# Graph layer: edge-message aggregation, per-graph attention, feed-forward and layer normalisation

A Trainium2 kernel in Tile, and a series of changes to it. Each change is traced through the code, then its result is given.

The kernel walks 128 blocks of 1024 edges: GpSimd gathers source rows into `xs`, TensorE forms edge features in the `pe` PSUM tiles, VectorE and ScalarE make `msg`, and one-hot matmuls sum the messages into windows that `edge_place` adds to `xT`. Between blocks a `Work` scheduler emits pieces of `attention_front`, `attention_back` and `dense` for sixteen 512-node chunks, each released by flags such as `front`, `scores`, `dense` and `done`. TensorE runs in code order under `manual_schedule`, as VectorE and ScalarE do before block 26, while tile slots and tracked dependencies order the rest. From block 104 a modelled clock `t` picks what is emitted next, and `edge_messages` is queued behind the instructions in `newest`. A general path under `tc.If(wide > 0)` serves destinations that do not fit the windows.

## The inputs

The reference program's inputs, by name, type and shape:

~~~text
x: float32 [8192, 256]
src: int32 [131072]
dst: int32 [131072]
edge_attr_64: float32 [131072, 64]
L0_gnn_w_e: float32 [64, 256]
L0_gnn_b_e: float32 [256]
L0_gnn_w1: float32 [256, 256]
L0_gnn_b1: float32 [256]
L0_gnn_w2: float32 [256, 256]
L0_gnn_b2: float32 [256]
L0_gnn_bn1_g: float32 [256]
L0_gnn_bn1_b: float32 [256]
L0_gnn_in_w: float32 [768, 256]
L0_gnn_in_b: float32 [768]
L0_gnn_out_w: float32 [256, 256]
L0_gnn_out_b: float32 [256]
L0_gnn_bn2_g: float32 [256]
L0_gnn_bn2_b: float32 [256]
L0_gnn_m_w1: float32 [256, 512]
L0_gnn_m_b1: float32 [512]
L0_gnn_m_w2: float32 [512, 256]
L0_gnn_m_b2: float32 [256]
L0_gnn_bn3_g: float32 [256]
L0_gnn_bn3_b: float32 [256]
~~~

## The kernel

This version passes the check below.

~~~python
from contextlib import ExitStack
import concourse.bass as bass
import concourse.tile as tile
from concourse import mybir
from concourse.bass import ds
from concourse.masks import make_identity
from concourse._compat import with_exitstack
FP = mybir.dt.float32
I32 = mybir.dt.int32
AF = mybir.ActivationFunctionType
ALU = mybir.AluOpType
AX = mybir.AxisListType
PSUM = bass.MemoryType.PSUM
DRAM = bass.MemoryType.DRAM
PE = mybir.EngineType.PE
P = 128
N, C, E, ED, H, NPG = 8192, 256, 131072, 64, 4, 32
DH = C // H
KC = C // P
BE = 1024
NB = E // BE
NH = 4
WN = P // NH
TJ = BE // NH // P
TB = NH * TJ
QR = 32
EQ = P // QR
NPB = N // NB
WB = 160
WL = 48
CH = 512
NCH = N // CH
BPC = NB // NCH
TN = CH // P
GT = P // NPG
NX = 20
ND = 2
NV = 26
TAIL = 104
AGG_ROWS = N + 2 * P
TE = 8
RS = 1.0 / (1.0 + 1e-5) ** 0.5
LN_EPS = 1e-5
REST = -1.0
VECS = ["b1", "b2", "bn1_g", "bn1_b", "in_b", "out_b", "bn2_g", "bn2_b", "m_b1", "m_b2", "bn3_g", "bn3_b"]
@with_exitstack
def gnn_kernel(ctx: ExitStack, tc: tile.TileContext, x, src, dst, edge_attr, w, out):
    nc = tc.nc
    const = ctx.enter_context(tc.tile_pool(name="const", bufs=1))
    dram = ctx.enter_context(tc.tile_pool(name="dram", bufs=1, space=DRAM))
    srcd = const.tile([P, ND * NH, TJ], I32, name="srcd")
    for b in range(ND):
        for m in range(EQ):
            (nc.sync, nc.scalar)[m % 2].dma_start(
                srcd[m * QR : (m + 1) * QR, b * NH : (b + 1) * NH, :],
                src[b * BE : (b + 1) * BE].rearrange("(h r m j) -> m r h j", h=NH, r=QR, m=EQ)[m],
            )
    ident = const.tile([P, P], FP, name="ident")
    make_identity(nc, ident)
    iota_n = const.tile([P, WB], FP, name="iota_n")
    nc.gpsimd.iota(iota_n, pattern=[[1, WB]], base=0, channel_multiplier=0, allow_small_or_imprecise_dtypes=True)
    iota_p = const.tile([P, 1], FP, name="iota_p")
    nc.gpsimd.iota(iota_p, pattern=[[0, 1]], base=0, channel_multiplier=1, allow_small_or_imprecise_dtypes=True)
    eps_t = const.tile([P, 1], FP, name="eps_t")
    nc.vector.memset(eps_t, LN_EPS)
    sel = const.tile([P, P], FP, name="sel")
    nc.vector.memset(sel, 0.0)
    for h in range(NH):
        nc.vector.memset(sel[h * QR : h * QR + 1, :], 1.0)
    xb = dram.tile([N, C], FP, name="xb")
    agg = dram.tile([AGG_ROWS, C], FP, name="agg")
    srci = const.tile([P, NB, TB], I32, name="srci")
    rel = const.tile([P, NB, TB], FP, name="rel")
    wrow = const.tile([P, NB], FP, name="wrow")
    width = const.tile([1, 1], I32, name="width")
    we = const.tile([P, ED // QR, C], FP, name="we")
    be = const.tile([P, TJ, C], FP, name="be")
    w1 = const.tile([P, KC, C], FP, name="w1")
    w2 = const.tile([P, KC, C], FP, name="w2")
    mw1 = const.tile([P, KC, 2 * C], FP, name="mw1")
    mw2 = const.tile([P, 2 * KC, C], FP, name="mw2")
    inT = const.tile([P, KC, 3 * C], FP, name="inT")
    outT = const.tile([P, KC, C], FP, name="outT")
    nrows = sum(w[v].shape[0] // P for v in VECS)
    vec = const.tile([P, nrows], FP, name="vec")
    col = {}
    r = 0
    for v in VECS:
        n = w[v].shape[0] // P
        col[v] = (r, n)
        r += n
    def v_(name, i=0, n=1):
        return vec[:, col[name][0] + i : col[name][0] + i + n]
    bd = const.tile([P, TN, H, GT, NPG], FP, name="bd")
    s1 = const.tile([P, KC], FP, name="s1")
    s2 = const.tile([P, KC], FP, name="s2")
    s3 = const.tile([P, KC], FP, name="s3")
    s12 = const.tile([P, KC], FP, name="s12")
    cA = const.tile([P, KC], FP, name="cA")
    c3 = const.tile([P, KC], FP, name="c3")
    fast = ExitStack()
    epool = fast.enter_context(tc.tile_pool(name="edge", bufs=1))
    npool = fast.enter_context(tc.tile_pool(name="node", bufs=1))
    pps = fast.enter_context(tc.tile_pool(name="fast_ps", bufs=1, space=PSUM))
    def bank():
        return pps.tile([P, CH], FP, name="at", tag="at", bufs=3)
    def bank2():
        return pps.tile([P, 2, CH], FP, name="pe", tag="pe", bufs=2)
    xs_of = {}
    def gather(b):
        xs = epool.tile([P, NH, TJ, C], FP, name="xs", tag="xs", bufs=4)
        for h in range(NH):
            for j in range(TJ):
                idx = srcd[:, b * NH + h, j : j + 1] if b < ND else srci[:, b, h * TJ + j : h * TJ + j + 1]
                nc.gpsimd.indirect_dma_start(
                    out=xs[:, h, j, :],
                    out_offset=None,
                    in_=x if b < NX else xb[:, :],
                    in_offset=bass.IndirectOffsetOnAxis(ap=idx, axis=0),
                )
        xs_of[b] = xs
    ea_of = {}
    def load_edges(b):
        ea = ea_of[b] = epool.tile([P, BE // P * ED], FP, name="ea", tag="ea", bufs=2)
        nc.sync.dma_start(ea, edge_attr[b * BE : (b + 1) * BE, :].rearrange("(p q) d -> p (q d)", p=P))
    gather(0)
    load_edges(0)
    gather(1)
    load_edges(1)
    eaT_of = {}
    def edge_transpose(b):
        ea = ea_of.pop(b)
        eaT = eaT_of[b] = epool.tile([P, TJ * ED // QR, EQ, QR], FP, name="eaT", tag="eaT", bufs=2)
        nc.vector.transpose(eaT, ea.rearrange("p (m t d) -> p t m d", m=EQ, d=QR))
    with tc.tile_pool(name="setup", bufs=1) as sp:
        srci_r = npool.tile([P, BE], I32, name="srci_r", tag="y")
        dsti_r = npool.tile([P, BE], I32, name="dsti_r", tag="h1")
        nc.sync.dma_start(srci_r, src.rearrange("(s e) -> s e", s=NB))
        nc.sync.dma_start(dsti_r, dst.rearrange("(s e) -> s e", s=NB))
        for h in range(NH):
            nc.scalar.dma_start(we[h * QR : (h + 1) * QR], w["w_e"].rearrange("(i d) c -> d i c", d=QR))
        nc.scalar.dma_start(be, w["b_e"][None, None, :].to_broadcast([P, TJ, C]))
        in_r = npool.tile([P, 3 * KC, C], FP, name="in_r", tag="m1")
        out_r = npool.tile([P, KC, C], FP, name="out_r", tag="vn")
        nc.scalar.dma_start(in_r, w["in_w"].rearrange("(o p) c -> p o c", p=P))
        vec_r = npool.tile([nrows, P], FP, name="vec_r", tag="pr")
        for v in VECS:
            r, n = col[v]
            nc.sync.dma_start(vec_r[r : r + n, :], w[v].rearrange("(r p) -> r p", p=P))
        nc.scalar.dma_start(out_r, w["out_w"].rearrange("(o p) c -> p o c", p=P))
        for b in range(2):
            edge_transpose(b)
            load_edges(b + 2)
        srcf = npool.tile([P, NH * TJ, EQ, QR], FP, name="srcf", tag="zT")
        for h in range(NH):
            nc.vector.tensor_copy(
                srcf[:, h * TJ : (h + 1) * TJ],
                srci_r[:, h * BE // NH : (h + 1) * BE // NH].rearrange("s (r m j) -> s j m r", r=QR, m=EQ),
            )
        for h in range(NH):
            ps = bank()[:, : TJ * NB].rearrange("p (j s) -> p j s", j=TJ)
            for j in range(TJ):
                nc.tensor.transpose(ps[:, j, :], srcf[:, h * TJ + j].rearrange("s m r -> s (m r)"), ident)
            nc.vector.tensor_copy(srci[:, :, h * TJ : (h + 1) * TJ].rearrange("p s j -> p j s"), ps)
        nc.vector.memset(bd, 0.0)
        def turned(rows, cols, no):
            for o in range(no):
                ps = bank()[:, : KC * P].rearrange("p (k n) -> p k n", k=KC)
                for k in range(KC):
                    nc.tensor.transpose(ps[:, k, :], rows[:, o, k * P : (k + 1) * P], ident)
                nc.scalar.copy(cols[:, :, o * P : (o + 1) * P], ps)
        turned(in_r, inT, 3 * KC)
        ps = bank()[:, :nrows]
        nc.tensor.transpose(ps, vec_r, ident[:nrows, :nrows])
        nc.vector.tensor_copy(vec, ps)
        for s, g in ((s1, "bn1_g"), (s2, "bn2_g"), (s3, "bn3_g")):
            nc.vector.tensor_scalar(s, v_(g, 0, KC), RS, None, ALU.mult)
        nc.vector.tensor_add(s12, s1, s2)
        t1 = sp.tile([P, KC], FP, name="t1")
        t2 = sp.tile([P, KC], FP, name="t2")
        nc.vector.tensor_mul(t1, s1, v_("b2", 0, KC))
        nc.vector.tensor_mul(t2, s2, v_("out_b", 0, KC))
        nc.vector.tensor_add(t1, t1, v_("bn1_b", 0, KC))
        nc.vector.tensor_add(t2, t2, v_("bn2_b", 0, KC))
        nc.vector.tensor_add(cA, t1, t2)
        t3 = sp.tile([P, KC], FP, name="t3")
        nc.vector.tensor_mul(t3, s3, v_("m_b2", 0, KC))
        nc.vector.tensor_add(c3, t3, v_("bn3_b", 0, KC))
        turned(out_r, outT, KC)
        dstf = npool.tile([P, NH * TJ, EQ, QR], FP, name="dstf", tag="oT")
        for h in range(NH):
            nc.vector.tensor_copy(
                dstf[:, h * TJ : (h + 1) * TJ],
                dsti_r[:, h * BE // NH : (h + 1) * BE // NH].rearrange("s (r m j) -> s j m r", r=QR, m=EQ),
            )
        dst3 = dstf.rearrange("s (h j) m r -> s h (j m r)", j=TJ)
        lo = sp.tile([P, NH], FP, name="lo")
        hi = sp.tile([P, NH], FP, name="hi")
        nc.vector.tensor_reduce(lo, dst3, AX.X, ALU.min)
        nc.vector.tensor_reduce(hi, dst3, AX.X, ALU.max)
        nc.vector.tensor_sub(dst3, dst3, lo[:, :, None].to_broadcast([P, NH, BE // NH]))
        for h in range(NH):
            ps = bank()[:, : TJ * NB].rearrange("p (j s) -> p j s", j=TJ)
            for j in range(TJ):
                nc.tensor.transpose(ps[:, j, :], dstf[:, h * TJ + j].rearrange("s m r -> s (m r)"), ident)
            nc.vector.tensor_copy(rel[:, :, h * TJ : (h + 1) * TJ].rearrange("p s j -> p j s"), ps)
        base = sp.tile([P, 1], FP, name="base")
        nc.vector.tensor_scalar(base, iota_p, float(NPB), float(-WL), ALU.mult, ALU.add)
        over = sp.tile([P, 3, NH], FP, name="over")
        nc.vector.tensor_sub(over[:, 0, :], hi, lo)
        nc.vector.tensor_scalar(over[:, 0, :], over[:, 0, :], float(WN - 1), None, ALU.subtract)
        nc.vector.tensor_scalar(lo, lo, base, None, ALU.subtract)
        nc.vector.tensor_scalar(over[:, 1, :], lo, -1.0, None, ALU.mult)
        nc.vector.tensor_scalar(over[:, 2, :], hi, base, float(WB - 1), ALU.subtract, ALU.subtract)
        worst = sp.tile([P, 1], FP, name="worst")
        nc.vector.tensor_reduce(worst, over.rearrange("p a h -> p (a h)"), AX.X, ALU.max)
        lo2 = npool.tile([P, NH, WN], FP, name="lo2", tag="qk")
        nc.vector.tensor_copy(lo2, lo[:, :, None].to_broadcast([P, NH, WN]))
        iota_w = sp.tile([P, 1], FP, name="iota_w")
        nc.vector.tensor_copy(iota_w, iota_p)
        for h in range(1, NH):
            step = sp.tile([P, 1], FP, name="step", tag="step", bufs=2)
            nc.vector.tensor_scalar(step, iota_p, float(h * WN), float(-WN), ALU.is_ge, ALU.mult)
            nc.vector.tensor_add(iota_w, iota_w, step)
        ps = bank()[:, : 2 * NB].rearrange("p (i s) -> p i s", i=2)
        nc.tensor.transpose(ps[:, 0, :], lo2.rearrange("p h n -> p (h n)"), ident)
        nc.tensor.transpose(ps[:, 1, :], worst.to_broadcast([P, P]), ident)
        nc.vector.tensor_scalar(wrow, ps[:, 0, :], iota_w, None, ALU.add)
        widthf = sp.tile([1, 1], FP, name="widthf")
        nc.vector.tensor_reduce(widthf, ps[0:1, 1, :], AX.X, ALU.max)
        nc.vector.tensor_scalar(widthf, widthf, 0.0, None, ALU.max)
        nc.vector.tensor_copy(width, widthf)
    def attention_front(n0, st, pool, bank):
        xn = st["xn"] = pool.tile([P, TN, C], FP, name="xn", tag="xn", bufs=4)
        nc.sync.dma_start(xn, x[ds(n0, CH), :].rearrange("(t p) c -> p t c", p=P))
        yield REST
        xT = st["xT"] = pool.tile([P, KC, CH], FP, name="xT", tag="xT", bufs=4)
        hA = st["hA"] = pool.tile([P, KC, CH], FP, name="hA", tag="hA", bufs=4)
        for k in range(KC):
            ps = bank()
            for t in range(TN):
                nc.tensor.transpose(ps[:, t * P : (t + 1) * P], xn[:, t, k * P : (k + 1) * P], ident)
            nc.scalar.copy(xT[:, k, :], ps)
            nc.scalar.activation(
                hA[:, k, :], xT[:, k, :], AF.Identity, scale=s12[:, k : k + 1], bias=cA[:, k : k + 1]
            )
        yield 0.9
        qk = st["qk"] = pool.tile([P, 2 * KC, CH], FP, name="qk", tag="qk")
        for o in range(2 * KC):
            ps = bank()
            for k in range(KC):
                nc.tensor.matmul(
                    ps, inT[:, k, o * P : (o + 1) * P], xT[:, k, :], start=(k == 0), stop=(k == KC - 1)
                )
            nc.scalar.activation(qk[:, o, :], ps, AF.Identity, bias=v_("in_b", o))
            st["front"] = o == 2 * KC - 1
            yield 1.7
    def attention_back(st, pool, bank, bank2):
        xT, hA, qk = st["xT"], st["hA"], st["qk"]
        vn = pool.tile([P, TN, C], FP, name="vn", tag="vn")
        for t0 in range(0, TN, 2):
            ps = bank()
            for t in range(t0, t0 + 2):
                for k in range(KC):
                    nc.tensor.matmul(
                        ps[:, (t - t0) * C : (t - t0 + 1) * C],
                        xT[:, k, t * P : (t + 1) * P],
                        inT[:, k, 2 * C :],
                        start=(k == 0),
                        stop=(k == KC - 1),
                    )
            nc.vector.tensor_copy(vn[:, t0 : t0 + 2, :].rearrange("p t c -> p (t c)"), ps)
            st["v"] = t0 + 2 == TN
            yield 1.7
        pr = pool.tile([P, TN, H, NPG], FP, name="pr", tag="pr")
        for hh in range(H // 2):
            two = bank2()
            for t in range(TN):
                for s in range(2):
                    a = t * P
                    nc.tensor.matmul(
                        two[:, s, a : a + P],
                        qk[s * DH : (s + 1) * DH, hh, a : a + P],
                        qk[s * DH : (s + 1) * DH, KC + hh, a : a + P],
                        start=True,
                        stop=True,
                    )
            two4 = two.rearrange("p s (t k) -> p s t k", t=TN)
            for g in range(GT):
                q = slice(g * NPG, (g + 1) * NPG)
                nc.scalar.copy(pr[q, :, 2 * hh : 2 * hh + 2, :].rearrange("p t s k -> p s t k"), two4[q, :, :, q])
        st["scores"] = True
        yield 1.8
        prf = pr.rearrange("p t h k -> p (t h k)")
        pr3 = pr.rearrange("p t h k -> p (t h) k")
        mx = pool.tile([P, TN * H], FP, name="mx", tag="mx")
        nc.vector.tensor_reduce(mx, pr3, AX.X, ALU.max)
        nc.vector.tensor_sub(pr3, pr3, mx[:, :, None].to_broadcast([P, TN * H, NPG]))
        nc.scalar.activation(prf, prf, AF.Exp, scale=1.0 / DH**0.5)
        yield 0.0
        sm = pool.tile([P, TN * H], FP, name="sm", tag="sm")
        nc.vector.tensor_reduce(sm, pr3, AX.X, ALU.add)
        nc.vector.reciprocal(sm, sm)
        nc.vector.tensor_mul(pr3, pr3, sm[:, :, None].to_broadcast([P, TN * H, NPG]))
        for g in range(GT):
            q = slice(g * NPG, (g + 1) * NPG)
            nc.vector.transpose(bd[q, :, :, g, :].rearrange("p t h q -> p (t h) q"), pr3[q])
        yield REST
        oT = pool.tile([P, KC, CH], FP, name="oT", tag="oT")
        for k in range(KC):
            ps = bank()
            for t in range(TN):
                for s in range(2):
                    h = 2 * k + s
                    nc.tensor.matmul(
                        ps[s * DH : (s + 1) * DH, t * P : (t + 1) * P],
                        vn[:, t, h * DH : (h + 1) * DH],
                        bd[:, t, h].rearrange("p g q -> p (g q)"),
                        start=True,
                        stop=True,
                    )
            nc.scalar.activation(oT[:, k, :], ps, AF.Identity, bias=v_("in_b", 2 * KC + k))
        yield 1.8
        for o in range(KC):
            ps = bank()
            for k in range(KC):
                nc.tensor.matmul(
                    ps, outT[:, k, o * P : (o + 1) * P], oT[:, k, :], start=(k == 0), stop=(k == KC - 1)
                )
            nc.vector.scalar_tensor_tensor(
                hA[:, o, :], ps, s2[:, o : o + 1], hA[:, o, :], op0=ALU.mult, op1=ALU.add
            )
            st["done"] = o == KC - 1
            yield 1.7
    def dense(n0, st, pool, bank, t_a=0, t_z=TN, own=("h1", "m1", "zT", "y", "")):
        assert st["done"]
        nt = t_z - t_a
        cs, ts, part = slice(t_a * P, t_z * P), slice(t_a, t_z), nt / TN
        xn, tT, hA = st["xn"][:, ts, :], st["xT"][:, :, cs], st["hA"][:, :, cs]
        def layer(wt, nk, o, act):
            ps = bank()[:, : nt * P]
            for k in range(nk):
                nc.tensor.matmul(
                    ps, wt[:, k, o * P : (o + 1) * P], act[:, k, :], start=(k == 0), stop=(k == nk - 1)
                )
            return ps
        h1 = pool.tile([P, KC, nt * P], FP, name="h1", tag=own[0])
        for o in range(KC):
            nc.scalar.activation(h1[:, o, :], layer(w1, KC, o, tT), AF.Relu, bias=v_("b1", o))
            yield 1.7 * part
        for o in range(KC):
            nc.vector.scalar_tensor_tensor(
                hA[:, o, :], layer(w2, KC, o, h1), s1[:, o : o + 1], hA[:, o, :], op0=ALU.mult, op1=ALU.add
            )
            yield 1.7 * part
        m1 = pool.tile([P, 2 * KC, nt * P], FP, name="m1", tag=own[1])
        for o in range(2 * KC):
            nc.scalar.activation(m1[:, o, :], layer(mw1, KC, o, hA), AF.Relu, bias=v_("m_b1", o))
            yield 1.7 * part
        zT = pool.tile([P, KC, nt * P], FP, name="zT", tag=own[2])
        for o in range(KC):
            nc.scalar.activation(
                zT[:, o, :], hA[:, o, :], AF.Identity, scale=s3[:, o : o + 1], bias=c3[:, o : o + 1]
            )
        for o in range(KC):
            nc.vector.scalar_tensor_tensor(
                zT[:, o, :], layer(mw2, 2 * KC, o, m1), s3[:, o : o + 1], zT[:, o, :], op0=ALU.mult, op1=ALU.add
            )
            yield 3.4 * part
        y = pool.tile([P, nt, C], FP, name="y", tag=own[3])
        st6 = pool.tile([P, TN, 6], FP, name="st", tag="st" + own[4])
        mv = pool.tile([P, TN, 2], FP, name="mv", tag="mv" + own[4])
        for t2 in range(0, nt, 2):
            n2 = min(2, nt - t2)
            ps = bank()[:, : n2 * C].rearrange("p (t c) -> p t c", t=n2)
            for t in range(n2):
                for k in range(KC):
                    nc.tensor.transpose(
                        ps[:, t, k * P : (k + 1) * P], zT[:, k, (t2 + t) * P : (t2 + t + 1) * P], ident
                    )
            nc.vector.tensor_add(y[:, t2 : t2 + n2, :], ps, xn[:, t2 : t2 + n2, :])
        for t in range(nt):
            nc.vector.bn_stats(st6[:, t, :], y[:, t, :])
            nc.vector.bn_aggr(mv[:, t, :], st6[:, t, :])
        rstd = pool.tile([P, TN], FP, name="rstd", tag="rstd" + own[4])
        nc.scalar.activation(rstd[:, :nt], mv[:, :nt, 1], AF.Sqrt, bias=eps_t)
        st["dense"] = t_z == TN
        yield 0.9 * part
        nc.vector.reciprocal(rstd[:, :nt], rstd[:, :nt])
        for t in range(nt):
            nc.vector.tensor_scalar(
                y[:, t, :], y[:, t, :], mv[:, t, 0:1], rstd[:, t : t + 1], ALU.subtract, ALU.mult
            )
        nc.sync.dma_start(out[ds(n0 + t_a * P, nt * P), :].rearrange("(t p) c -> p t c", p=P), y)
        yield 0.0
    chunk = [{} for _ in range(NCH)]
    pe_of, msg_of, oh_of, newest = {}, {}, {}, {}
    def edge_products(b):
        eaT = eaT_of.pop(b).rearrange("p t m r -> p t (m r)")
        pes = [bank2().rearrange("p i (j c) -> p i j c", j=TJ) for _ in range(2)]
        pe_of[b, 0], pe_of[b, 2] = pes
        quarter = [slice(h * QR, (h + 1) * QR) for h in range(NH)]
        if b < NX:
            for h, rows in enumerate(quarter):
                nc.tensor.matmul(
                    pes[h // 2][:, h % 2], sel[rows, :], be[rows], start=True, stop=False, skip_group_check=True
                )
        for j in range(TJ):
            for i in range(ED // QR):
                for h, rows in enumerate(quarter):
                    nc.tensor.matmul(
                        pes[h // 2][:, h % 2, j, :], eaT[rows, j * ED // QR + i, :], we[rows, i, :],
                        start=(b >= NX and i == 0), stop=(i == 1), skip_group_check=True,
                    )
    def next_edges(b):
        if b < NB:
            edge_transpose(b)
        if b + 2 < NB:
            load_edges(b + 2)
    def edge_messages(b):
        xs = xs_of.pop(b)
        msg = msg_of[b] = epool.tile([P, NH, TJ, C], FP, name="msg", tag="msg", bufs=3)
        n = 2 if b < NB - 1 else 1
        for h in range(0, NH, 2):
            pe = pe_of.pop((b, h))
            for u in range(0, 2, n):
                hs = slice(h + u, h + u + n)
                nc.vector.tensor_add(msg[:, hs], pe[:, u : u + n], xs[:, hs])
                nc.scalar.activation(msg[:, hs], msg[:, hs], AF.Relu)
    def edge_hot(b):
        oh = oh_of[b] = epool.tile([P, TB, WN], FP, name="oh", tag="oh", bufs=2)
        nc.vector.tensor_tensor(
            oh,
            iota_n[:, None, :WN].to_broadcast([P, TB, WN]),
            rel[:, b, :, None].to_broadcast([P, TB, WN]),
            ALU.is_equal,
        )
    def edge_sums(blocks):
        pw = pps.tile([P, 2, C], FP, name="pw", tag="pw", bufs=1)
        for i, b in enumerate(blocks):
            msg, oh = msg_of.pop(b), oh_of.pop(b)
            for j in range(TJ):
                for h in range(NH):
                    nc.tensor.matmul(
                        pw[h * WN : (h + 1) * WN, i, :], oh[:, h * TJ + j, :], msg[:, h, j, :],
                        start=(j == 0), stop=(j == TJ - 1), skip_group_check=True,
                    )
        n = len(blocks)
        ws = epool.tile([P, 2, C], FP, name="ws", tag="ws", bufs=2)
        newest["ws"] = nc.scalar.copy(ws[:, :n], pw[:, :n]).ins
        oh2 = epool.tile([P, 2, WB], FP, name="oh2", tag="oh2")
        for i, b in enumerate(blocks):
            nc.vector.tensor_scalar(oh2[:, i, :], iota_n, wrow[:, b : b + 1], None, ALU.is_equal)
        return blocks, ws, oh2
    def edge_place(blocks, ws, oh2):
        l2 = pps.tile([P, KC, C], FP, name="l2", tag="pw", bufs=1)
        last = len(blocks) - 1
        for i in range(last + 1):
            for k in range(KC):
                nc.tensor.matmul(
                    l2[:, k, i * NPB : i * NPB + WB], ws[:, i, k * P : (k + 1) * P], oh2[:, i, :],
                    start=(i == 0 and k == 0), stop=(i == last), skip_group_check=True,
                )
        n = blocks[0] * NPB - WL
        end = n + last * NPB + WB
        for c in range(max(n, 0) // CH, (min(end, N) - 1) // CH + 1):
            assert chunk[c]["v"]
            a, z = max(n, c * CH), min(end, (c + 1) * CH)
            xT = chunk[c]["xT"][:, :, a - c * CH : z - c * CH]
            newest["xT"] = nc.vector.tensor_add(xT, l2[:, :, a - n : z - n], xT).ins
    xp_of = {}
    steps = [[("m1", 0, 2), ("y", 2, 1)], [("h1", 3, 1), ("zT", 4, 1)], [("m1", 5, 2), ("y", 7, 1)],
             [("h1", 8, 1), ("zT", 9, 1)], [("m1", 10, 2), ("y", 12, 1)], [("h1", 13, 1), ("zT", 14, 1)],
             [("y", 15, 1)]]
    def rows(ap, c, n):
        return ap[c * CH : (c + n) * CH, :].rearrange("(p t) c -> p t c", p=P)
    def copy_load(i):
        for tag, c, n in steps[i] if i < len(steps) else []:
            xp = xp_of[c] = npool.tile([P, n * TN, C], FP, name="xp", tag=tag)
            nc.sync.dma_start(xp, rows(x, c, n))
    def copy_store(i):
        for _, c, n in steps[i] if 0 <= i < len(steps) else []:
            xp = xp_of.pop(c)
            nc.vector.tensor_add(xp, xp, be[:, 0:1, :].to_broadcast([P, n * TN, C]))
            nc.sync.dma_start(rows(xb, c, n), xp)
    class Work:
        def __init__(self, n):
            self.streams = [[] for _ in range(n)]
            self.rest, self.turn, self.owed = [0] * n, 0, 0.0
            self.at, self.placed_at = [0.0] * n, 0.0
        def add(self, stream, ready, gen):
            self.streams[stream].append((ready, gen))
        def may(self, i):
            s = self.streams[i]
            return s and not self.rest[i] and s[0][0]()
        def run(self, us):
            self.owed += us
            n = len(self.streams)
            self.rest = [max(r - 1, 0) for r in self.rest]
            while self.owed > 0:
                turns = [i % n for i in range(self.turn, self.turn + n)]
                i = next((i for i in turns if self.may(i)), None)
                if i is None:
                    break
                t = next(self.streams[i][0][1], None)
                if t is None:
                    self.streams[i].pop(0)
                elif t == REST:
                    self.rest[i] = 2
                else:
                    self.owed -= t
                    self.turn = (i + 1) % n
            self.owed = min(self.owed, 2.0)
        def step(self, t, until):
            n = len(self.streams)
            for i in [k % n for k in range(self.turn, self.turn + n)]:
                while self.streams[i] and self.streams[i][0][0]() and t >= self.at[i]:
                    d = next(self.streams[i][0][1], None)
                    if d is None:
                        self.streams[i].pop(0)
                        self.at[i] = max(self.at[i], self.placed_at)
                    elif d == REST:
                        self.at[i] = t + 6.0
                    elif d > 0:
                        t += d
                        self.at[i], self.turn = t + 0.5, (i + 1) % n
                        return t
            later = [a for a, q in zip(self.at, self.streams) if q and q[0][0]() and a > t]
            return min([until, *later])
        def finish(self):
            while any(self.streams):
                self.run(1e9)
    BACK, FRONT, DENSE, DENSE2 = range(4)
    work = Work(4)
    PER = 5.1
    PER_X = 4.2
    OTHER = ("vn", "qk", "oT", "pr", "o")
    placed = -1
    with tc.manual_schedule(engines={PE}):
        def last_of(c, t_z=TN):
            return min((c * CH + t_z * P - 1 + WL) // NPB, NB - 1)
        def summed(c, t_z=TN):
            last = last_of(c, t_z)
            return lambda: placed >= last and chunk[c].get("done") and not xp_of and b > 2
        for c in range(NCH):
            st, before, same = chunk[c], chunk[c - 1], chunk[c - 4]
            front = attention_front(c * CH, st, npool, bank)
            if c < 2:
                next(front)
                next(front)
            work.add(
                FRONT,
                lambda c=c, b=before, s=same: (c < 1 or b.get("scores"))
                and (c < 4 or s.get("dense")),
                front,
            )
            work.add(BACK, lambda s=st: s.get("front"), attention_back(st, npool, bank, bank2))
            if c < NCH - 2:
                work.add(DENSE, summed(c), dense(c * CH, st, npool, bank))
        for i, c, t_a, t_z in (
            (DENSE2, NCH - 2, 0, 2), (DENSE, NCH - 2, 2, 4), (DENSE2, NCH - 1, 0, 2), (DENSE, NCH - 1, 2, 3),
            (DENSE2, NCH - 1, 3, 4),
        ):
            d = dense(c * CH, chunk[c], npool, bank, t_a, t_z, *([OTHER] if i == DENSE2 else []))
            ready = summed(c, t_z)
            if i == DENSE2:
                ready = lambda r=ready: r() and chunk[NCH - 1].get("done")
            work.add(i, ready, d)
        early = ExitStack()
        early.enter_context(tc.manual_schedule(engines={mybir.EngineType.DVE, mybir.EngineType.Activation}))
        sums, waiting = None, []
        b = 0
        while b < TAIL:
            if b == NV:
                early.close()
            blocks, per = range(b, b + 2), 2 * (PER_X if b < NX else PER)
            for i in blocks:
                if i + 2 < NB:
                    gather(i + 2)
                if 4 <= i < 8:
                    wt, name = ((w1, "w1"), (w2, "w2"), (mw1, "m_w1"), (mw2, "m_w2"))[i - 4]
                    nc.sync.dma_start(wt, w[name].rearrange("(k p) m -> p k m", p=P))
            edge_products(b)
            next_edges(b + 2)
            edge_messages(b)
            if waiting:
                sums = edge_sums(waiting)
            waiting = list(blocks)
            edge_products(b + 1)
            next_edges(b + 3)
            edge_messages(b + 1)
            work.run(0.3 * per)
            copy_store(b // 2 - 1)
            copy_load(b // 2)
            if sums:
                edge_place(*sums)
                placed, sums = sums[0][-1], None
            work.run(0.2 * per)
            for i in blocks:
                edge_hot(i)
            work.run(0.5 * per)
            b += 2
        came = [11.5 + 10.06 * (i + 1) for i in range(NB)]
        t, p, m, s, l = came[b - 2] + 20, b, b, b - 2, b - 2
        added = dict((i, came[i] + 2.0) for i in range(b))
        summed_at, bank_free = {}, t
        work.at = [t] * len(work.streams)
        while l < NB:
            times = [1e9] * 4
            if l < s:
                times[0] = summed_at[l] + 1.5
            elif s < m:
                times[1] = max(added[s] + 1.2, bank_free)
            if p < NB and m == p:
                times[2] = added[p - 1]
            if m < p:
                times[3] = came[m]
            if t >= times[0]:
                edge_place(*sums)
                placed = l
                t += 0.75
                bank_free = work.placed_at = t + 0.7
                l += 1
            elif t >= times[1]:
                sums = edge_sums([s])
                t += 1.2
                summed_at[s] = t
                s += 1
            elif t >= times[2]:
                if p + 2 < NB:
                    gather(p + 2)
                edge_products(p)
                next_edges(p + 2)
                edge_hot(p)
                t += 2.1
                p += 1
            elif t >= times[3]:
                with ExitStack() as behind:
                    for i in newest.values():
                        behind.enter_context(tc.issue_after(i))
                    edge_messages(m)
                added[m] = max(t, came[m], added[m - 1] + 0.5) + 2.0
                m += 1
            else:
                t = work.step(t, min(times))
        work.finish()
    fast.close()
    wide = nc.values_load(width[0:1, 0:1])
    with tc.If(wide > 0):
        with tc.tile_pool(name="gen", bufs=1) as pool, tc.tile_pool(name="gen_ps", bufs=1, space=PSUM) as ps_pool:
            iota_g = pool.tile([P, P], FP, name="iota_g")
            nc.vector.tensor_copy(iota_g, iota_n[:, :P])
            gwe = pool.tile([ED, C], FP, name="gwe")
            nc.sync.dma_start(gwe, w["w_e"])
            before = pool.tile([P, P], FP, name="before")
            nc.vector.tensor_scalar(before, iota_g, iota_p, None, ALU.is_lt)
            spare = pool.tile([P, 1], FP, name="spare")
            nc.vector.tensor_scalar(spare, iota_p, float(AGG_ROWS - P), None, ALU.add)
            zeros = pool.tile([P, C], FP, name="zeros")
            nc.vector.memset(zeros, 0.0)
            nc.sync.dma_start(
                agg.rearrange("(p r) c -> p r c", p=P), zeros[:, None, :].to_broadcast([P, AGG_ROWS // P, C])
            )
            with tc.For_i(0, E, P * TE) as e0:
                ea = pool.tile([P, TE, ED], FP, name="gea")
                nc.sync.dma_start(ea, edge_attr[ds(e0, P * TE), :].rearrange("(p j) d -> p j d", j=TE))
                si = pool.tile([P, TE], I32, name="gsi")
                nc.sync.dma_start(si, src[ds(e0, P * TE)].rearrange("(p j) -> p j", j=TE))
                di = pool.tile([P, TE], I32, name="gdi")
                nc.sync.dma_start(di, dst[ds(e0, P * TE)].rearrange("(p j) -> p j", j=TE))
                df = pool.tile([P, TE], FP, name="gdf")
                nc.vector.tensor_copy(df, di)
                xs = pool.tile([P, TE, C], FP, name="gxs")
                for j in range(TE):
                    nc.gpsimd.indirect_dma_start(
                        out=xs[:, j, :],
                        out_offset=None,
                        in_=xb[:, :],
                        in_offset=bass.IndirectOffsetOnAxis(ap=si[:, j : j + 1], axis=0),
                    )
                for j in range(TE):
                    tp = ps_pool.tile([ED, P], FP, name="gtp", bufs=1)
                    nc.tensor.transpose(tp, ea[:, j, :], ident)
                    et = pool.tile([ED, P], FP, name="get", bufs=2)
                    nc.scalar.copy(et, tp)
                    pe = ps_pool.tile([P, C], FP, name="gpe", bufs=2)
                    nc.tensor.matmul(pe, et, gwe, start=True, stop=True)
                    msg = pool.tile([P, C], FP, name="gmsg", bufs=2)
                    nc.vector.tensor_add(msg, pe, xs[:, j, :])
                    nc.scalar.activation(msg, msg, AF.Relu)
                    d = df[:, j : j + 1]
                    pt = ps_pool.tile([P, P], FP, name="gpt", bufs=1)
                    nc.tensor.transpose(pt, d.to_broadcast([P, P]), ident)
                    same = pool.tile([P, P], FP, name="gsame", bufs=2)
                    nc.vector.tensor_scalar(same, pt, d, None, ALU.is_equal)
                    pw = ps_pool.tile([P, C], FP, name="gpw", bufs=2)
                    nc.tensor.matmul(pw, same, msg, start=True, stop=True)
                    ws = pool.tile([P, C], FP, name="gws", bufs=2)
                    nc.vector.tensor_copy(ws, pw)
                    dup = pool.tile([P, 4], FP, name="gdup", bufs=2)
                    scr = pool.tile([P, P], FP, name="gscr", bufs=2)
                    nc.vector.scalar_tensor_tensor(
                        scr, same, 1.0, before, op0=ALU.mult, op1=ALU.mult, accum_out=dup[:, 0:1]
                    )
                    nc.vector.tensor_scalar(dup[:, 1:2], dup[:, 0:1], 0.0, None, ALU.is_gt)
                    nc.vector.tensor_sub(dup[:, 2:3], spare, d)
                    nc.vector.tensor_mul(dup[:, 3:4], dup[:, 1:2], dup[:, 2:3])
                    wi = pool.tile([P, 1], I32, name="gwi", bufs=2)
                    nc.vector.tensor_add(wi, dup[:, 3:4], d)
                    nc.gpsimd.indirect_dma_start(
                        out=agg[:, :],
                        out_offset=bass.IndirectOffsetOnAxis(ap=wi[:, :1], axis=0),
                        in_=ws,
                        in_offset=None,
                        compute_op=ALU.add,
                    )
        with tc.tile_pool(name="gfin", bufs=1) as pool, tc.tile_pool(name="gfin_ps", bufs=1, space=PSUM) as ps_pool:
            def gbank():
                return ps_pool.tile([P, CH], FP, name="gat", tag="gat", bufs=4)
            def gbank2():
                return ps_pool.tile([P, 2, CH], FP, name="gat2", tag="gat2", bufs=2)
            with tc.For_i(0, N, CH) as n0:
                st = {}
                for _ in attention_front(n0, st, pool, gbank):
                    pass
                for _ in attention_back(st, pool, gbank, gbank2):
                    pass
                tn = pool.tile([P, TN, C], FP, name="tn")
                nc.sync.dma_start(tn, agg[ds(n0, CH), :].rearrange("(t p) c -> p t c", p=P))
                for k in range(KC):
                    ps = gbank()
                    for t in range(TN):
                        nc.tensor.transpose(ps[:, t * P : (t + 1) * P], tn[:, t, k * P : (k + 1) * P], ident)
                    nc.vector.tensor_add(st["xT"][:, k, :], ps, st["xT"][:, k, :])
                for _ in dense(n0, st, pool, gbank):
                    pass
_WEIGHTS = ["w_e", "b_e", "w1", "b1", "w2", "b2", "bn1_g", "bn1_b", "in_w", "in_b", "out_w", "out_b",
            "bn2_g", "bn2_b", "m_w1", "m_b1", "m_w2", "m_b2", "bn3_g", "bn3_b"]
_INS = ["x", "src", "dst", "edge_attr_64"] + [f"L0_gnn_{n}" for n in _WEIGHTS]
def kernel(**inputs):
    import numpy as _np
    import concourse.bacc as _bacc
    from concourse.bass_utils import run_bass_kernel_spmd as _run
    nc = _bacc.Bacc("TRN2", target_bir_lowering=False, num_devices=1)
    arrays, args = {}, {}
    for name in _INS:
        a = _np.ascontiguousarray(inputs[name])
        arrays[f"in_{name}_dram"] = a
        args[name] = nc.dram_tensor(
            f"in_{name}_dram", a.shape, mybir.dt.from_np(a.dtype), kind="ExternalInput"
        ).ap()
    out = nc.dram_tensor("out_0_dram", (N, C), FP, kind="ExternalOutput").ap()
    with tile.TileContext(nc) as tc:
        gnn_kernel(
            tc, args["x"], args["src"], args["dst"], args["edge_attr_64"],
            {n: args[f"L0_gnn_{n}"] for n in _WEIGHTS}, out,
        )
    r = _run(nc, [arrays], core_ids=[0])
    return r.results[0]["out_0_dram"]
~~~

## The check

Each version is built for the chip and then run in the instruction-level simulator with its race detector on. The run must end, and the outputs must be finite and agree with the reference within bounds. A version can fail by a data race (a PSUM bank conflict among them), a semaphore race, a deadlock, NaN or inf, wrong values, a read of memory that it has not written, or a refusal by the build. The simulator fills memory that was never written with NaN and refuses most reads of bytes that still belong to an earlier tile. Tile gives a tile its slot at its first write; tiles of one tag take their slots in the order in which the code first writes them, while other ready work may be reordered; a deadlock over slots is found when the kernel is built.

## Change 1, to the kernel above

~~~diff
--- before.py
+++ after.py
@@ -53,7 +53,7 @@
         for m in range(EQ):
             (nc.sync, nc.scalar)[m % 2].dma_start(
                 srcd[m * QR : (m + 1) * QR, b * NH : (b + 1) * NH, :],
-                src[b * BE : (b + 1) * BE].rearrange("(h r m j) -> m r h j", h=NH, r=QR, m=EQ)[m],
+                src[b * BE : (b + 1) * BE].rearrange("(g j r m) -> m r g j", j=TJ, r=QR, m=EQ)[m],
             )
     ident = const.tile([P, P], FP, name="ident")
     make_identity(nc, ident)
~~~

The change loads `srcd`, the source indices of the first `ND` blocks, with edges split as `(g j r m)` where they were split as `(h r m j)`. Two things are to be checked: whether the source pattern and its `srcd` slice agree in shape and cover every edge once, and whether each `srcd` entry names the same edge as `eaT` and `rel` at that partition and column.

`[m]` fixes `m`, so the new source has axes `r g j` of 32 x 4 x 2, the shape of `srcd[m * QR : (m + 1) * QR, b * NH : (b + 1) * NH, :]`. Its offset is 256g + 128j + 4r + m with j < 2, r < 32 and m < 4, which takes each of 0 to 1023 once. The shapes agree and every edge is covered once.

`load_edges` puts edges 8p to 8p + 7 on partition p. After `edge_transpose` and the matmul on quadrant h, partition 32m + r, column (h, j) of `pe` holds edge 256h + 8r + 2m + j. `rel` comes from `"s (r m j) -> s j m r"` and names the same edge. `srcd` now names edge 256h + 128j + 4r + m there: at partition 0, h = 0, j = 1, the features and destination are edge 1's and the gathered row is edge 128's.

`gather` uses `srcd` for `b < ND`, so in blocks 0 and 1 `edge_messages` adds the wrong node's row before the Relu. `edge_place` carries those sums into the first nodes' `xT`, and their outputs are wrong.

Verdict: it gives wrong values.

Result: the version gave wrong values.

~~~text
output 0 (8192, 256): relative error 3.733e-02 (under 2e-2 is asked for); farthest at (126, 26): 3.1250133514404297 for 1.31206476688385
~~~

## Change 2, to the kernel above

~~~diff
--- before.py
+++ after.py
@@ -41,6 +41,8 @@
 TE = 8
 RS = 1.0 / (1.0 + 1e-5) ** 0.5
 LN_EPS = 1e-5
+RB = 8
+R0 = 31
 REST = -1.0
 VECS = ["b1", "b2", "bn1_g", "bn1_b", "in_b", "out_b", "bn2_g", "bn2_b", "m_b1", "m_b2", "bn3_g", "bn3_b"]
 @with_exitstack
@@ -70,6 +72,7 @@
     xb = dram.tile([N, C], FP, name="xb")
     agg = dram.tile([AGG_ROWS, C], FP, name="agg")
     srci = const.tile([P, NB, TB], I32, name="srci")
+    srcr = const.tile([P, P], I32, name="srcr")
     rel = const.tile([P, NB, TB], FP, name="rel")
     wrow = const.tile([P, NB], FP, name="wrow")
     width = const.tile([1, 1], I32, name="width")
@@ -107,10 +110,25 @@
     def bank2():
         return pps.tile([P, 2, CH], FP, name="pe", tag="pe", bufs=2)
     xs_of = {}
+    xr_of = {}
+    by_row = range(R0, NB, RB)
+    def load_rows(b):
+        q = next((q for q in by_row if b < q), None)
+        if q is None or b < q - RB:
+            return
+        if q not in xr_of:
+            xr_of[q] = epool.tile([P, C], FP, name="xr", tag="xr", bufs=2)
+        p0, p1 = ((b - q + RB + k) * P // RB for k in range(2))
+        _, rows = nc.values_load_multi_w_load_instructions(
+            srcr[q : q + 1, p0:p1], engines=(mybir.EngineType.SP,), min_val=0, max_val=N - 1,
+            skip_runtime_bounds_check_because="indices of nodes",
+        )
+        for p, row in enumerate(rows, p0):
+            nc.sync.dma_start(xr_of[q][p : p + 1, :], (x if q < NX else xb)[ds(row, 1), :])
     def gather(b):
         xs = epool.tile([P, NH, TJ, C], FP, name="xs", tag="xs", bufs=4)
         for h in range(NH):
-            for j in range(TJ):
+            for j in range(TJ - (b in by_row and h == NH - 1)):
                 idx = srcd[:, b * NH + h, j : j + 1] if b < ND else srci[:, b, h * TJ + j : h * TJ + j + 1]
                 nc.gpsimd.indirect_dma_start(
                     out=xs[:, h, j, :],
@@ -157,6 +175,7 @@
                 srcf[:, h * TJ : (h + 1) * TJ],
                 srci_r[:, h * BE // NH : (h + 1) * BE // NH].rearrange("s (r m j) -> s j m r", r=QR, m=EQ),
             )
+        nc.vector.tensor_copy(srcr, srcf[:, TB - 1].rearrange("s m r -> s (m r)"))
         for h in range(NH):
             ps = bank()[:, : TJ * NB].rearrange("p (j s) -> p j s", j=TJ)
             for j in range(TJ):
@@ -417,6 +436,7 @@
             edge_transpose(b)
         if b + 2 < NB:
             load_edges(b + 2)
+        load_rows(b)
     def edge_messages(b):
         xs = xs_of.pop(b)
         msg = msg_of[b] = epool.tile([P, NH, TJ, C], FP, name="msg", tag="msg", bufs=3)
@@ -425,7 +445,14 @@
             pe = pe_of.pop((b, h))
             for u in range(0, 2, n):
                 hs = slice(h + u, h + u + n)
-                nc.vector.tensor_add(msg[:, hs], pe[:, u : u + n], xs[:, hs])
+                by = (msg[:, hs], pe[:, u : u + n], xs[:, hs])
+                if b in by_row and hs.stop == NH:
+                    a, p, g = (t.rearrange("p h j c -> p (h j) c") for t in by)
+                    k = a.shape[1] - 1
+                    nc.vector.tensor_add(a[:, :k], p[:, :k], g[:, :k])
+                    nc.vector.tensor_add(a[:, k], p[:, k], xr_of.pop(b))
+                else:
+                    nc.vector.tensor_add(*by)
                 nc.scalar.activation(msg[:, hs], msg[:, hs], AF.Relu)
     def edge_hot(b):
         oh = oh_of[b] = epool.tile([P, TB, WN], FP, name="oh", tag="oh", bufs=2)
@@ -536,7 +563,7 @@
     PER_X = 4.2
     OTHER = ("vn", "qk", "oT", "pr", "o")
     placed = -1
-    with tc.manual_schedule(engines={PE}):
+    with tc.manual_schedule(engines={PE, mybir.EngineType.SP}):
         def last_of(c, t_z=TN):
             return min((c * CH + t_z * P - 1 + WL) // NPB, NB - 1)
         def summed(c, t_z=TN):
@@ -586,10 +613,10 @@
             if waiting:
                 sums = edge_sums(waiting)
             waiting = list(blocks)
+            work.run(0.2 * per)
             edge_products(b + 1)
             next_edges(b + 3)
             edge_messages(b + 1)
-            work.run(0.3 * per)
             copy_store(b // 2 - 1)
             copy_load(b // 2)
             if sums:
@@ -598,9 +625,9 @@
             work.run(0.2 * per)
             for i in blocks:
                 edge_hot(i)
-            work.run(0.5 * per)
+            work.run(0.6 * per)
             b += 2
-        came = [11.5 + 10.06 * (i + 1) for i in range(NB)]
+        came = [11.5 + 1.2575 * ((i + 1) * TB - sum(q <= i for q in by_row)) for i in range(NB)]
         t, p, m, s, l = came[b - 2] + 20, b, b, b - 2, b - 2
         added = dict((i, came[i] + 2.0) for i in range(b))
         summed_at, bank_free = {}, t
~~~

The change fetches one `xs` column of every eighth block from `R0` by single-row SP DMAs into `xr`, orders SP manually and shifts the `work.run` shares and `came`. Two things are to be checked: whether the scores' `bank2` slots come free without `edge_messages` waiting on later PE work through `newest`, and whether `xr` holds all `P` rows of the column `gather` skips.

`bank2` has two slots. `edge_products(p)` takes both until the `tensor_add`s of `edge_messages(p)` have read them, and in the tail those adds are traced under `issue_after` for `newest["xT"]`, the add of the last `edge_place`. Played out from the state the 52 main iterations leave, with times counted from `came[102]`, the tail emits `edge_products(114)` at 111.25 and `edge_sums([113])` at 113.35. `came[114]` is 118.205 and `edge_place` is due at 116.05, so at 114.55 `work.step` runs `BACK`, whose next piece is chunk 15's scores. Block 113's `edge_place` follows, and only then `edge_messages(114)`.

PE keeps code order. The scores' first matmul waits for a `pe` slot; block 114 holds both; its adds stand behind block 113's `xT` add; that add reads `l2`, whose matmuls stand on PE behind the scores. The circle is closed, and block 113's `oh2` stays held with it.

`load_rows` fills each `xr` in eight calls of 16 rows from `srcr`, the skipped column (h, j) = (3, 1), so `xr` is whole. The deadlock is over `pe`.

Verdict: it deadlocks.

Result: the version deadlocked.

~~~text
DeadlockException: Deadlock detected!
Tile oh2_15931 (needed by I-15932, InstTensorScalarPtr from kernel.py::480) is waiting for a slot of tag 'oh2' (without tag= or offset=, a tile's tag is its name) of pool 'edge' (bufs=1); all of that tag's slots are held by oh2_15757.
Tile xs_15988 (needed by I-15991, InstDMACopy from kernel.py::133) is waiting for a slot of tag 'xs' (without tag= or offset=, a tile's tag is its name) of pool 'edge' (bufs=4); all of that tag's slots are held by xs_15366, xs_15509, xs_15648, xs_15822.
Tile eaT_15865 (needed by I-15866, InstStreamTranspose from kernel.py::152) is waiting for a slot of tag 'eaT' (without tag= or offset=, a tile's tag is its name) of pool 'edge' (bufs=2); all of that tag's slots are held by eaT_15552, eaT_15691.
[cut]
~~~

## Change 3, to the kernel above

~~~diff
--- before.py
+++ after.py
@@ -41,6 +41,8 @@
 TE = 8
 RS = 1.0 / (1.0 + 1e-5) ** 0.5
 LN_EPS = 1e-5
+RB = 8
+R0 = 31
 REST = -1.0
 VECS = ["b1", "b2", "bn1_g", "bn1_b", "in_b", "out_b", "bn2_g", "bn2_b", "m_b1", "m_b2", "bn3_g", "bn3_b"]
 @with_exitstack
@@ -70,6 +72,7 @@
     xb = dram.tile([N, C], FP, name="xb")
     agg = dram.tile([AGG_ROWS, C], FP, name="agg")
     srci = const.tile([P, NB, TB], I32, name="srci")
+    srcr = const.tile([P, P], I32, name="srcr")
     rel = const.tile([P, NB, TB], FP, name="rel")
     wrow = const.tile([P, NB], FP, name="wrow")
     width = const.tile([1, 1], I32, name="width")
@@ -107,10 +110,28 @@
     def bank2():
         return pps.tile([P, 2, CH], FP, name="pe", tag="pe", bufs=2)
     xs_of = {}
+    xr_of = {}
+    by_row = range(R0, NB, RB)
+    def load_rows(b):
+        q = next((q for q in by_row if b < q), None)
+        if q is None or b < q - RB:
+            return
+        if q not in xr_of:
+            xr_of[q] = epool.tile([P, C], FP, name="xr", tag="xr", bufs=2)
+        p0, p1 = ((b - q + RB + k) * P // RB for k in range(2))
+        _, rows = nc.values_load_multi_w_load_instructions(
+            srcr[q : q + 1, p0:p1], engines=(mybir.EngineType.SP,), min_val=0, max_val=N - 1,
+            skip_runtime_bounds_check_because="indices of nodes",
+        )
+        for p, row in enumerate(rows, p0):
+          with ExitStack() as behind:
+            if 0:
+                behind.enter_context(tc.issue_after(newest["ea"]))
+            nc.sync.dma_start(xr_of[q][p : p + 1, :], (x if q < NX else xb)[ds(row, 1), :])
     def gather(b):
         xs = epool.tile([P, NH, TJ, C], FP, name="xs", tag="xs", bufs=4)
         for h in range(NH):
-            for j in range(TJ):
+            for j in range(TJ - (b in by_row and h == NH - 1)):
                 idx = srcd[:, b * NH + h, j : j + 1] if b < ND else srci[:, b, h * TJ + j : h * TJ + j + 1]
                 nc.gpsimd.indirect_dma_start(
                     out=xs[:, h, j, :],
@@ -157,6 +178,7 @@
                 srcf[:, h * TJ : (h + 1) * TJ],
                 srci_r[:, h * BE // NH : (h + 1) * BE // NH].rearrange("s (r m j) -> s j m r", r=QR, m=EQ),
             )
+        nc.vector.tensor_copy(srcr, srcf[:, TB - 1].rearrange("s m r -> s (m r)"))
         for h in range(NH):
             ps = bank()[:, : TJ * NB].rearrange("p (j s) -> p j s", j=TJ)
             for j in range(TJ):
@@ -417,6 +439,7 @@
             edge_transpose(b)
         if b + 2 < NB:
             load_edges(b + 2)
+        load_rows(b)
     def edge_messages(b):
         xs = xs_of.pop(b)
         msg = msg_of[b] = epool.tile([P, NH, TJ, C], FP, name="msg", tag="msg", bufs=3)
@@ -425,7 +448,14 @@
             pe = pe_of.pop((b, h))
             for u in range(0, 2, n):
                 hs = slice(h + u, h + u + n)
-                nc.vector.tensor_add(msg[:, hs], pe[:, u : u + n], xs[:, hs])
+                by = (msg[:, hs], pe[:, u : u + n], xs[:, hs])
+                if b in by_row and hs.stop == NH:
+                    a, p, g = (t.rearrange("p h j c -> p (h j) c") for t in by)
+                    k = a.shape[1] - 1
+                    nc.vector.tensor_add(a[:, :k], p[:, :k], g[:, :k])
+                    nc.vector.tensor_add(a[:, k], p[:, k], xr_of.pop(b))
+                else:
+                    nc.vector.tensor_add(*by)
                 nc.scalar.activation(msg[:, hs], msg[:, hs], AF.Relu)
     def edge_hot(b):
         oh = oh_of[b] = epool.tile([P, TB, WN], FP, name="oh", tag="oh", bufs=2)
@@ -586,10 +616,10 @@
             if waiting:
                 sums = edge_sums(waiting)
             waiting = list(blocks)
+            work.run(0.2 * per)
             edge_products(b + 1)
             next_edges(b + 3)
             edge_messages(b + 1)
-            work.run(0.3 * per)
             copy_store(b // 2 - 1)
             copy_load(b // 2)
             if sums:
@@ -598,10 +628,10 @@
             work.run(0.2 * per)
             for i in blocks:
                 edge_hot(i)
-            work.run(0.5 * per)
+            work.run(0.6 * per)
             b += 2
-        came = [11.5 + 10.06 * (i + 1) for i in range(NB)]
-        t, p, m, s, l = came[b - 2] + 20, b, b, b - 2, b - 2
+        came = [11.5 + 1.2575 * ((i + 1) * TB - sum(q <= i for q in by_row)) for i in range(NB)]
+        t, p, m, s, l = came[b - 2] + 24, b, b, b - 2, b - 2
         added = dict((i, came[i] + 2.0) for i in range(b))
         summed_at, bank_free = {}, t
         work.at = [t] * len(work.streams)
~~~

The change fetches one `xs` column of every eighth block from `R0` by single-row SP DMAs into `xr`, and shifts the `work.run` shares, `came` and the tail's starting `t`. Two things are to be checked: whether `xr` holds all `P` rows of the column `gather` skips, and whether the scores' `bank2` slots come free without `edge_messages` waiting on later PE work through `newest`.

`load_rows(b)` picks the `q` in `by_row` with q - 8 <= b < q and loads 16 rows from partition 16(b - q + 8). `next_edges` is called for every block from 2 on, so eight calls fill partitions 0 to 127, the last one emitted while block q - 3 is handled. `srcr` copies `srcf[:, TB - 1]`, which is (h, j) = (3, 1) in `(m r)` order: the column `gather` skips and `a[:, k]` names. Each q is at least 31, so rows come from `xb`, stored in full by the iteration `b` = 14, before `load_rows(23)`, the first call that loads, in the iteration `b` = 20. `xr` is whole.

In the main loop every `work.run` follows an `edge_messages`, so the `pe` readers stand earlier in the code than the scores. In the tail, chunk 14's scores are emitted with block 108's `pe` tiles unread, but then `l`, `s` and `m` are all 108: no sum or place is open. `edge_messages(108)` stands behind block 107's `edge_place`, which precedes the scores on PE. Chunk 15's scores come after `edge_messages(114)`, when `pe_of` is empty. No wait points at later PE work.

Verdict: it passes the check.

Result: the version passed the check.

## Change 4, on top of change 3

~~~diff
--- before.py
+++ after.py
@@ -124,9 +124,6 @@
             skip_runtime_bounds_check_because="indices of nodes",
         )
         for p, row in enumerate(rows, p0):
-          with ExitStack() as behind:
-            if 0:
-                behind.enter_context(tc.issue_after(newest["ea"]))
             nc.sync.dma_start(xr_of[q][p : p + 1, :], (x if q < NX else xb)[ds(row, 1), :])
     def gather(b):
         xs = epool.tile([P, NH, TJ, C], FP, name="xs", tag="xs", bufs=4)
@@ -566,7 +563,7 @@
     PER_X = 4.2
     OTHER = ("vn", "qk", "oT", "pr", "o")
     placed = -1
-    with tc.manual_schedule(engines={PE}):
+    with tc.manual_schedule(engines={PE, mybir.EngineType.SP}):
         def last_of(c, t_z=TN):
             return min((c * CH + t_z * P - 1 + WL) // NPB, NB - 1)
         def summed(c, t_z=TN):
@@ -584,7 +581,7 @@
                 and (c < 4 or s.get("dense")),
                 front,
             )
-            work.add(BACK, lambda s=st: s.get("front"), attention_back(st, npool, bank, bank2))
+            work.add(BACK, lambda s=st: s.get("front") and (not pe_of or not s.get("v") or s.get("scores")), attention_back(st, npool, bank, bank2))
             if c < NCH - 2:
                 work.add(DENSE, summed(c), dense(c * CH, st, npool, bank))
         for i, c, t_a, t_z in (
~~~

The change removes the disabled `issue_after` block, puts SP under the manual schedule, and lets `attention_back` start its scores only while `pe_of` is empty. Two things are to be checked: whether each SP DMA, in code order, waits on nothing that needs a later SP DMA, and whether `chunk[c]["v"]` is still set before each `edge_place` that asserts it.

On SP, `load_edges(b + 2)` needs one of two `ea` slots, and `next_edges` emits `edge_transpose(b)`, the old tile's only reader, just before it. The first `xr` row for q is emitted from block q - 10, after `edge_messages(q - 16)` has read the tile it replaces. `xn` has four slots, and front c >= 4 is admitted only once chunk c - 4 has set `dense`, after its last read of `xn`. Output stores read a `y` finished earlier, and rows of `xb` follow `copy_store`. Each SP DMA waits only on earlier code, so code order on SP closes no circle.

The gate tests `pe_of` only between `v` and `scores`, and in the main loop `pe_of` is empty at every `work.run`. In the tail, `v` of chunk 14 is set before block 106 is placed; block 111 is the first to assert it. The gate moves chunk 14's scores to just after `edge_messages(108)`. `v` of chunk 15 is set before block 113 is placed, and block 119 is the first to assert it. Chunk 15's scores follow `edge_messages(114)`, so both `pe` slots have earlier readers.

Verdict: it passes the check.

Result: the version passed the check.

## Change 5, on top of change 3

~~~diff
--- before.py
+++ after.py
@@ -109,7 +109,7 @@
         return pps.tile([P, CH], FP, name="at", tag="at", bufs=3)
     def bank2():
         return pps.tile([P, 2, CH], FP, name="pe", tag="pe", bufs=2)
-    xs_of = {}
+    xs_of, newest = {}, {}
     xr_of = {}
     by_row = range(R0, NB, RB)
     def load_rows(b):
@@ -125,7 +125,7 @@
         )
         for p, row in enumerate(rows, p0):
           with ExitStack() as behind:
-            if 0:
+            if 1:
                 behind.enter_context(tc.issue_after(newest["ea"]))
             nc.sync.dma_start(xr_of[q][p : p + 1, :], (x if q < NX else xb)[ds(row, 1), :])
     def gather(b):
@@ -143,7 +143,7 @@
     ea_of = {}
     def load_edges(b):
         ea = ea_of[b] = epool.tile([P, BE // P * ED], FP, name="ea", tag="ea", bufs=2)
-        nc.sync.dma_start(ea, edge_attr[b * BE : (b + 1) * BE, :].rearrange("(p q) d -> p (q d)", p=P))
+        newest["ea"] = nc.sync.dma_start(ea, edge_attr[b * BE : (b + 1) * BE, :].rearrange("(p q) d -> p (q d)", p=P)).ins
     gather(0)
     load_edges(0)
     gather(1)
@@ -416,7 +416,7 @@
         nc.sync.dma_start(out[ds(n0 + t_a * P, nt * P), :].rearrange("(t p) c -> p t c", p=P), y)
         yield 0.0
     chunk = [{} for _ in range(NCH)]
-    pe_of, msg_of, oh_of, newest = {}, {}, {}, {}
+    pe_of, msg_of, oh_of = {}, {}, {}
     def edge_products(b):
         eaT = eaT_of.pop(b).rearrange("p t m r -> p t (m r)")
         pes = [bank2().rearrange("p i (j c) -> p i j c", j=TJ) for _ in range(2)]
@@ -584,7 +584,7 @@
                 and (c < 4 or s.get("dense")),
                 front,
             )
-            work.add(BACK, lambda s=st: s.get("front"), attention_back(st, npool, bank, bank2))
+            work.add(BACK, lambda s=st: s.get("front") and (not pe_of or not s.get("v") or s.get("scores")), attention_back(st, npool, bank, bank2))
             if c < NCH - 2:
                 work.add(DENSE, summed(c), dense(c * CH, st, npool, bank))
         for i, c, t_a, t_z in (
~~~

The change queues the row DMAs into `xr` behind the latest `ea` load, recorded in `newest`, and lets `attention_back` start its scores only while `pe_of` is empty. Two things are to be checked: whether the `ea` entry leaves the edges `edge_messages` takes from `newest` free of a cycle, and whether the gated scores get their `bank2` slots without waiting on later PE work.

`next_edges(b)` calls `load_edges(b + 2)` and then `load_rows(b)`, so each row DMA is queued behind an `ea` load already emitted; once `b + 2 < NB` fails, that is the load of block 127. The load waits for an `ea` slot whose reader, `edge_transpose(b)`, stands before it, and no row DMA feeds it. `edge_messages` now also enters `issue_after` for `newest["ea"]`, an SP instruction, but its body traces only VectorE adds and ScalarE activations, so this entry gives it no edge. `xT` and `ws` give the edges they gave. No cycle arises.

`pe_of` gains two entries in `edge_products` and loses both in `edge_messages`. When it is empty, every reader of the two `pe` slots has been emitted; in the tail the adds of `edge_messages` stand behind an `xT` add whose `edge_place` is also earlier and so ahead of the scores on PE. In the tail, chunk 14's scores are held while block 108 is open and come right after `edge_messages(108)`; chunk 15's come after `edge_messages(114)`. The main loop runs work only with `pe_of` empty. The scores' slots depend on no later PE work.

Verdict: it passes the check.

Result: the version passed the check.

## Change 6, on top of change 3

~~~diff
--- before.py
+++ after.py
@@ -631,7 +631,7 @@
             work.run(0.6 * per)
             b += 2
         came = [11.5 + 1.2575 * ((i + 1) * TB - sum(q <= i for q in by_row)) for i in range(NB)]
-        t, p, m, s, l = came[b - 2] + 24, b, b, b - 2, b - 2
+        t, p, m, s, l = came[b - 2] + 20, b, b, b - 2, b - 2
         added = dict((i, came[i] + 2.0) for i in range(b))
         summed_at, bank_free = {}, t
         work.at = [t] * len(work.streams)
~~~

The change starts the tail's modelled clock `t` at `came[b - 2] + 20` where it was `+ 24`, which can alter the order in which the tail emits its work. Two things are to be checked: whether `chunk[c]["v"]` is set before each `edge_place` that asserts it, and whether the scores' `bank2` slots come free without `edge_messages` waiting on later PE work through `newest`.

Block l is placed up to row 64l + 111, so chunk 14 is first asserted at block 111 and chunk 15 at block 119. Played out from the state the main loop leaves, with times counted from `came[102]`, `v` of chunk 14 is emitted at 41.05, before block 105 is placed, and `v` of chunk 15 at 108.65, before block 113 is summed. The assertion holds.

From 20 the clock reaches 111.25 when `edge_products(114)` takes both `pe` slots, and 113.35 when `edge_sums([113])` follows. At 114.55 `edge_messages(114)` still waits for `came[114]` = 118.205 and block 113's `edge_place` for 116.05, so `work.step` emits chunk 15's scores. `edge_place` of block 113 comes at 116.35 and sets `newest["xT"]`; `edge_messages(114)` comes after it.

On PE, in code order, the scores need a `pe` slot. Both are held until block 114's two adds run; those are queued behind block 113's `xT` add; it needs the `l2` matmuls, which are behind the scores. None can start. `oh2` of block 113, read by those matmuls, is never released, and the build deadlocks.

Verdict: it deadlocks.

Result: the version deadlocked.

~~~text
DeadlockException: Deadlock detected!
Tile oh2_15931 (needed by I-15932, InstTensorScalarPtr from kernel.py::483) is waiting for a slot of tag 'oh2' (without tag= or offset=, a tile's tag is its name) of pool 'edge' (bufs=1); all of that tag's slots are held by oh2_15757.
Tile xs_15988 (needed by I-15991, InstDMACopy from kernel.py::136) is waiting for a slot of tag 'xs' (without tag= or offset=, a tile's tag is its name) of pool 'edge' (bufs=4); all of that tag's slots are held by xs_15366, xs_15509, xs_15648, xs_15822.
Tile eaT_15865 (needed by I-15866, InstStreamTranspose from kernel.py::155) is waiting for a slot of tag 'eaT' (without tag= or offset=, a tile's tag is its name) of pool 'edge' (bufs=2); all of that tag's slots are held by eaT_15552, eaT_15691.
[cut]
~~~

## Change 7, to the kernel above

~~~diff
--- before.py
+++ after.py
@@ -188,11 +188,7 @@
         nc.vector.tensor_add(c3, t3, v_("bn3_b", 0, KC))
         turned(out_r, outT, KC)
         dstf = npool.tile([P, NH * TJ, EQ, QR], FP, name="dstf", tag="oT")
-        for h in range(NH):
-            nc.vector.tensor_copy(
-                dstf[:, h * TJ : (h + 1) * TJ],
-                dsti_r[:, h * BE // NH : (h + 1) * BE // NH].rearrange("s (r m j) -> s j m r", r=QR, m=EQ),
-            )
+        nc.vector.tensor_copy(dstf, dsti_r.rearrange("s (t r m) -> s t m r", r=QR, m=EQ))
         dst3 = dstf.rearrange("s (h j) m r -> s h (j m r)", j=TJ)
         lo = sp.tile([P, NH], FP, name="lo")
         hi = sp.tile([P, NH], FP, name="hi")
~~~

The change fills `dstf` with one copy that splits each block's edges as `(t r m)`, where a copy per `h` split them as `(r m j)`. Two things are to be checked: whether `lo` and `hi` still cover, for each `h`, the edges summed in that window, and whether each `rel` entry belongs to the same edge as `msg` at that partition and column.

`dst3` groups the eight columns of `dstf` by h, two to each. Under `(t r m)`, columns 2h and 2h + 1 hold edges 128t + 4r + m, which together are edges 256h to 256h + 255. `edge_sums` sums the messages of those same 256 edges into `pw[h * WN : (h + 1) * WN, i, :]`. So `lo` and `hi` still cover the window, and `wrow` and `width`, formed from them, keep their values; the change does not switch on the general path.

After the transposes, `rel` at partition 32m + r, column 2h + j, belongs to edge 256h + 128j + 4r + m. `msg` at that place is built from `eaT` and `srci` (`srcd` in blocks 0 and 1), all of which put edge 256h + 8r + 2m + j there. At partition 0, h = 0, j = 1, the message is edge 1's and the destination is edge 128's.

`edge_hot` compares `iota_n` with `rel`, so the matmul adds the message to the other edge's node. A message lands in the right row only where both edges share a destination. The two splits differ in all 128 blocks, and `edge_place` carries the misplaced sums into `xT`, so the output values are wrong.

Verdict: it gives wrong values.

Result: the version gave wrong values.

~~~text
output 0 (8192, 256): relative error 3.845e-01 (under 2e-2 is asked for); farthest at (1083, 26): 4.325575351715088 for 1.0073823928833008
~~~
